# A change to a kernel

A Trainium2 kernel in raw Bass. Each change is traced through the code before it is run; then its result is given, and at the end why.

## The inputs

The reference program's inputs, by name, type and shape:

~~~text
x: float32 [2, 512, 128]
ctx_1024: float32 [2, 77, 128]
L0_xattn_W_q: float32 [128, 1024]
L0_xattn_W_kv: float32 [128, 2048]
L0_xattn_W_out: float32 [1024, 128]
L0_xattn_ln_gamma: float32 [128]
L0_xattn_ln_beta: float32 [128]
L0_ffn_Wg: float32 [128, 8]
L0_ffn_bg: float32 [8]
L0_ffn_W1: float32 [8, 128, 512]
L0_ffn_b1: float32 [8, 512]
L0_ffn_W3: float32 [8, 128, 512]
L0_ffn_b3: float32 [8, 512]
L0_ffn_W2: float32 [8, 512, 128]
L0_ffn_b2: float32 [8, 128]
~~~

## The kernel

This version passes the check below. Parts that the changes do not touch are left out, as marked.

~~~python
from contextlib import ExitStack
import concourse.bass as bass
from concourse import mybir
F32 = mybir.dt.float32
F32R = mybir.dt.float32r
ALU = mybir.AluOpType
ACT = mybir.ActivationFunctionType
AX = mybir.AxisListType
P = 128
BANK = 512
EPS = 1e-5
HALF_ROOT = -0.5
E_BASE = 2.718281828459045
def build(nc, x, ctx_in, w_q, w_kv, w_out, gamma, beta, w_g, b_g, w_1, b_1, w_3, b_3, w_2, b_2, out):
    B, S, D = x.shape
    M = ctx_in.shape[1]
    INNER = w_q.shape[1]
    DH = 64
    H = INNER // DH
    PAIRS = H // 2
    E = w_1.shape[0]
    FF = w_1.shape[2]
    FC = FF // P
    T = B * S // P
    TB = S // P
    HM = H * M
    CH = -(-HM // P)
    N = B * S
    SCALE = DH ** -0.5
    assert D == P and TB * P == BANK and E == 8
    ctx = ExitStack()
    with ctx:
        def sb(name, shape, dt=F32):
            return ctx.enter_context(nc.sbuf_tensor(name, shape, dt))
        def sem(name):
            return ctx.enter_context(nc.semaphore(name))
        psum = ctx.enter_context(nc.psum_tensor("psum", [P, 8, BANK], F32))
        ident = sb("ident", [P, P])
# ... lines 39 to 47 left out
        VECS = 2 * E * FC + E + 2
# ... lines 49 to 51 left out
        b2T = vecs[:, 2 * E * FC:2 * E * FC + E]
# ... lines 53 to 60 left out
        voT = sb("voT", [P, B, HM])
        vo = sb("vo", [P, B, CH, P])
# ... lines 63 to 65 left out
        xn = sb("xn", [P, T, P])
        xnT = sb("xnT", [P, T, P])
        xn_hi = sb("xn_hi", [P, T, P], F32R)
        xn_lo = sb("xn_lo", [P, T, P], F32R)
        NP_ = 4
# ... lines 71 to 74 left out
        x2 = sb("x2", [P, T, P])
# ... lines 76 to 82 left out
        cmp_a = sb("cmp_a", [P, TB * E, E])
        cmp_b = sb("cmp_b", [P, TB * E, E])
# ... lines 85 to 89 left out
        combT = sb("combT", [E, N])
        comb_dram = nc.dram_tensor("comb_scratch", [E, N], F32, kind="Internal")
# ... lines 92 to 96 left out
        HB = 4
        old_prob = prob[:, :, :].rearrange("p n c -> p (n c)")
        silu, h, y_c = (old_prob[:, 2 * BANK * i:2 * BANK * (i + 1)].rearrange("p (n c) -> p n c", n=2) for i in range(3))
        h_hi, h_lo = (g[:, :, :].rearrange("p b c -> p (b c)")[:, 0:HB * BANK].rearrange("p (n c) -> p n c", n=HB)
                      for g in (g_hi, g_lo))
        acc = sb("acc", [P, 2, BANK])
# ... lines 103 to 113 left out
        xn_ok = [sem(f"xn_ok{n}") for n in range(3)]
# ... lines 115 to 120 left out
        st_mm = sem("st_mm")
        st_free = sem("st_free")
# ... lines 123 to 127 left out
        r_dve = sem("r_dve")
# ... lines 129 to 131 left out
        cb_first = [sem(f"cb_first{b}") for b in range(B)]
# ... lines 133 to 144 left out
        y_used = sem("y_used")
# ... lines 146 to 151 left out
        PER = BANK // (B * M)
        kv_groups = [range(i, min(i + PER, PAIRS)) for i in range(0, PAIRS, PER)]
        h_groups = [(par, g) for g in kv_groups for par in range(2)]
        def head_cols(a, par, g):
            return a[:, :, (par * PAIRS + g.start) * M:(par * PAIRS + g.stop) * M]
        def bank_heads(bank, g):
            return bank[:, 0:len(g) * B * M].rearrange("p (b n) -> p b n", b=B)
        plan = [("ctxT", 0)] + [("kT", i) for i in range(len(kv_groups))] + [("wqT", i) for i in range(PAIRS // 4)]
        plan += [("vecs", 0)]
        plan += [("g", 0), ("g", 1), ("xnT", 0)] + [("g", i) for i in range(2, len(h_groups))] + [("xnT", 1)]
        xn_tiles = [range(0, 1), range(1, TB), range(TB, T)]
        emptied_by = {"ctxT": "a", "vecs": "a", "wqT": "a", "kT": "a", "g": "ad", "xnT": "a"}
        PB = 8
        def empties(n, who):
            return sum(who in emptied_by[k] for k, _ in plan[:n + 1])
        place = {key: n for n, key in enumerate(plan)}
        LEAD = 4
        LAG_T = 3
        ORDER = [(j // 2, j % 2) for j in range(2 * FC)]
        FIRST_ORDER = [(0, 0), (1, 0), (2, 0), (3, 0), (2, 1), (3, 1), (0, 1), (1, 1)]
        LAST_ORDER = [(0, 0), (0, 1), (1, 0), (1, 1), (2, 0), (3, 0), (2, 1), (3, 1)]
        assert FC == 4
        FIRST_SPLIT = [2, 3, 0, 1]
        def order_of(e):
            return {0: FIRST_ORDER, E - 1: LAST_ORDER}.get(e, ORDER) if isinstance(e, int) else ORDER
        def split_count(e, c):
            return FIRST_SPLIT.index(c) + 1 if isinstance(e, int) and e == 0 else FC * e + (c + 1)
        def split_in(parts, tokens_part, e, c):
            if isinstance(e, int) and e == 0 and c < 2:
                return tokens_part[:, 3 * c:3 * c + 3, :]
            return parts[:, c, :, :]
        halves = [range(0, TB), range(TB, T)]
        norms = [halves[0], halves[0], halves[1], halves[1], halves[0], range(TB, T - 1), range(T - 1, T)]
        normed_by = [sum(len(g) for g in norms[:n + 1]) for n in range(len(norms))]
        vo_groups = [(b, range(i, min(i + 4, CH))) for b in range(B) for i in range(0, CH, 4)]
        stage = [("vT", i) for i in range(len(kv_groups))] + [("voT", i) for i in range(len(h_groups))]
        stage += [("xnT", 2)]
        stage += [("vo", i) for i in range(len(vo_groups))]
        pt_groups = [range(i, min(i + 4, CH)) for i in range(0, CH, 4)]
        for t in range(T):
            stage += [("pT", t, i) for i in range(len(pt_groups))] + ([("logits", 0)] if t == T - 2 else []) + [("y", t)]
            if t == T - 3:
                stage += [("xfT", 0)]
        stage += [("xfT", 1), ("logits", 1), ("combT", 0), ("combT", 1)]
        slot = {key: n for n, key in enumerate(stage)}
        def stage_bank(key):
            return psum[:, 7 - slot[key] % 2, :]
        def rows(c):
            return min(P, HM - c * P)
        RANKED = 2 + 2 * TB
        block = ctx.enter_context(nc.Block())
        @block.sync
        def _(sp):
            x_v = x.rearrange("b (t p) d -> p (b t) d", p=P)
            sp.dma_start(x_sb[:, 0:TB, :], x_v[:, 0:TB, :]).then_inc(ld["x0"], 16)
            sp.dma_start(wkv_sb[:, 0:INNER], w_kv[:, 0:INNER]).then_inc(ld["wk"], 16)
            row = 0
            for src in (b_1.rearrange("e (c p) -> (e c) p", p=P), b_3.rearrange("e (c p) -> (e c) p", p=P), b_2[:, :],
                        gamma.rearrange("(o p) -> o p", o=1), beta.rearrange("(o p) -> o p", o=1)):
                sp.dma_start(vec_rows[row:row + src.shape[0], :], src).then_inc(ld["vecs"], 16)
                row += src.shape[0]
            sp.dma_start(wkv_sb[:, INNER:2 * INNER], w_kv[:, INNER:2 * INNER]).then_inc(ld["wv"], 16)
            sp.dma_start(wout_sb[:, :, :], w_out.rearrange("(c p) d -> p c d", p=P)).then_inc(ld["wout"], 16)
            sp.dma_start(wg_sb[:, :], w_g[:, :]).then_inc(ld["router"], 16)
            sp.dma_start(bg_sb[:, :], b_g.partition_broadcast(P)).then_inc(ld["router"], 16)
            def load_expert(e):
                for c in range(FC):
                    cols = slice(c * P, (c + 1) * P)
                    if not isinstance(e, int) or e > 0:
                        sp.wait_ge(w_split, split_count(e - 1, c))
                    sp.dma_start(w_raw[:, c, 0, :], w_1[bass.ds(e, 1), :, cols].rearrange("a k n -> (a k) n")).then_inc(raw_ok[c], 16)
                    sp.dma_start(w_raw[:, c, 1, :], w_3[bass.ds(e, 1), :, cols].rearrange("a k n -> (a k) n")).then_inc(raw_ok[c], 16)
                    sp.dma_start(w_raw[:, c, 2, :], w_2[bass.ds(e, 1), cols, :].rearrange("a k n -> (a k) n")).then_inc(raw_ok[c], 16)
            load_expert(0)
            load_expert(1)
            for b in range(B):
                half = slice(b * BANK, (b + 1) * BANK)
                sp.wait_ge(st_free, slot[("combT", b)] + 1)
                sp.dma_start(comb_dram[:, half], combT[:, half]).then_inc(comb_st, 16)
                sp.wait_ge(comb_st, 16 * (b + 1))
                for e in range(E):
                    sp.dma_start(cb[:, e, half], comb_dram[e:e + 1, half].partition_broadcast(P)).then_inc(cb_ok if e else cb_first[b], 16)
            with sp.Fori(2, E) as e:
                load_expert(e)
            out_v = out.rearrange("b (t p) d -> p (b t) d", p=P)
            for b in range(B):
                sp.wait_ge(o_ok, b + 1)
                sp.dma_start(out_v[:, b * TB:(b + 1) * TB, :], xn[:, b * TB:(b + 1) * TB, :]).then_inc(stored, 16)
            sp.wait_ge(stored, 16 * B)
        @block.gpsimd
        def _(pool):
            pool.memset(ident[:, :], 0.0).then_inc(ident_z, 1)
            pool.wait_ge(ident_z, 1)
            pool.affine_select(out=ident[:, :], in_=ident[:, :], compare_op=ALU.not_equal, fill=1.0,
                               base=0, pattern=[[-1, P]], channel_multiplier=1).then_inc(ident_ok, 1)
            pool.memset(neg_half[:, :], HALF_ROOT).then_inc(const_ok, 1)
            pool.memset(lower[:, :, :], 1.0).then_inc(const_ok, 1)
            pool.wait_ge(const_ok, 2)
            pool.affine_select(out=lower[:, :, :], in_=lower[:, :, :], compare_op=ALU.is_gt, fill=0.0,
                               base=0, pattern=[[1, E], [-1, E]], channel_multiplier=0).then_inc(const_ok, 1)
            pool.memset(euler[:, :, :], E_BASE).then_inc(const_ok, 1)
            pool.memset(acc[:, :, :], 0.0).then_inc(acc_z, 1)
            def rstd_step(n):
                tiles = slice(norms[n].start, norms[n].stop)
                pool.wait_ge(ln_mv, normed_by[n])
                pool.tensor_scalar(rstd[:, tiles], mv[:, tiles, 1], EPS, None, ALU.add).then_inc(ln_pool, 1)
                pool.wait_ge(ln_pool, 2 * n + 1)
                pool.tensor_tensor(rstd[:, tiles], rstd[:, tiles], neg_half[:, tiles], ALU.pow).then_inc(ln_pool, 1)
            for n in range(4):
                rstd_step(n)
            second = slice(TB, T)
            pool.wait_ge(st_free, slot[("xnT", 2)] + 1)
            pool.tensor_tensor(xn_lo[:, second, :], xnT[:, second, :], xn_hi[:, second, :].bitcast(F32),
                               ALU.subtract).then_inc(xn_ok[2], 1)
            def lo_part(e, c):
                pool.wait_ge(hi_w, split_count(e, c))
                pool.tensor_tensor(split_in(w_lo, xn_lo, e, c), w_raw[:, c, :, :], split_in(w_hi, xn_hi, e, c).bitcast(F32),
                                   ALU.subtract).then_inc(w_split, 1)
            def add_x(t):
                pool.wait_ge(st_free, slot[("y", t)] + 1)
                pool.tensor_tensor(x2[:, t, :], x_sb[:, t, :], xf[:, t, :], ALU.add).then_inc(x2_ok, 1)
            for t in range(T):
                if t >= LAG_T:
                    add_x(t - LAG_T)
                if t - LAG_T == TB - 1:
                    rstd_step(4)
                if 4 <= t < 6:
                    lo_part(0, FIRST_SPLIT[t - 4])
                pool.wait_ge(s_rcp, t + 1)
                pool.tensor_tensor(prob[:, t % NP_, :].rearrange("p (h m) -> p h m", h=H),
                                   prob[:, t % NP_, :].rearrange("p (h m) -> p h m", h=H),
                                   rowsum[:, t, :].rearrange("p (h o) -> p h o", o=1).broadcast_to([P, H, M]),
                                   ALU.mult).then_inc(s_norm, 1)
            lo_part(0, FIRST_SPLIT[2])
            for t in range(T - LAG_T, T - 1):
                add_x(t)
            rstd_step(5)
            lo_part(0, FIRST_SPLIT[3])
            add_x(T - 1)
            rstd_step(6)
            lo_part(1, 0)
            pool.wait_ge(r_pr, 2)
            pool.tensor_tensor(expo[1][:, :, :], euler[:, :, :], expo[1][:, :, :], ALU.pow).then_inc(r_exp1, 1)
            pool.wait_ge(acc_z, 1)
            pool.sem_inc(acc_ok, 2)
            def accumulate(e, halves=range(B)):
                for b in halves:
                    pool.wait_ge(y_used, 2 * e + (b + 3))
                    pool.wait_ge(acc_ok, 2 * e + (b + 1))
                    pool.tensor_tensor(acc[:, b, :], acc[:, b, :], y_c[:, b, :], ALU.add).then_inc(acc_ok, 1)
            for c in range(1, FC // 2):
                lo_part(1, c)
# ... lines 304 to 314 left out
        def _(act):
# ... lines 316 to 318 left out
            def empty_xnT(n, bank):
                tiles = slice(xn_tiles[n].start, xn_tiles[n].stop)
                for dst in (xn_hi, xnT):
                    ins = act.activation(dst[:, tiles, :], bank[:, 0:len(xn_tiles[n]) * P].rearrange("p (a d) -> p a d", d=P),
                                         ACT.Identity, scale=gamma_sb, bias=beta_sb)
                return ins
# ... lines 325 to 345 left out
            def logits_of(b):
                return stage_bank(("logits", b))[:, 0:TB * E].rearrange("p (t e) -> p t e", e=E)
            def w_hi_part(e, c):
                act.wait_ge(raw_ok[c], 48 * e + 48)
                if isinstance(e, int) and e == 0:
                    if c < 2:
                        act.wait_ge(s_mm, T)
                elif not isinstance(e, int) or e > 1 or c >= 2:
                    act.wait_ge(g2_ok, HB + 2 * FC * e + (2 * c + 2 - 2 * FC))
                act.activation(split_in(w_hi, xn_hi, e, c), w_raw[:, c, :, :], ACT.Copy).then_inc(hi_w, 1)
            def empty_stage(key, dst, src):
                act.wait_ge(st_mm, slot[key] + 1)
                act.activation(dst, src, ACT.Copy).then_inc(st_free, 1)
            def empty_xfT(b):
                half = slice(b * BANK, (b + 1) * BANK)
                act.wait_ge(st_mm, slot[("xfT", b)] + 1)
                act.activation(xf_hi[:, half], stage_bank(("xfT", b)), ACT.Copy).then_inc(xf_hi_ok, 1)
                act.activation(xfT[:, half], stage_bank(("xfT", b)), ACT.Copy).then_inc(st_free, 1)
            def exps(t):
                act.wait_ge(s_sub, t + 1)
                act.activation(prob[:, t % NP_, :], prob[:, t % NP_, :], ACT.Exp).then_inc(s_exp, 1)
# ... lines 367 to 369 left out
            exps(0)
            for i, (par, g) in enumerate(h_groups):
                act.wait_ge(st_mm, slot[("voT", i)] + 1)
                act.activation(head_cols(voT, par, g), bank_heads(stage_bank(("voT", i)), g), ACT.Copy).then_inc(st_free, 1)
                if i == 3:
                    exps(1)
            def empty_chunks(key, g, dst):
                full = [c for c in g if rows(c) == P]
                src = stage_bank(key).rearrange("p (a d) -> p a d", d=P)
                ins = act.activation(dst[:, full[0]:full[-1] + 1, :], src[:, 0:len(full), :], ACT.Copy)
                if len(full) < len(g):
                    c = g[-1]
                    ins = act.activation(dst[0:rows(c), c, :], src[0:rows(c), len(full), :], ACT.Copy)
                ins.then_inc(st_free, 1)
            act.wait_ge(st_mm, slot[("xnT", 2)] + 1)
            empty_xnT(2, stage_bank(("xnT", 2))).then_inc(st_free, 1)
            for i, (b, g) in enumerate(vo_groups):
                act.wait_ge(st_mm, slot[("vo", i)] + 1)
                empty_chunks(("vo", i), g, vo[:, b])
            exps(2)
            for t in range(T):
                for i, g in enumerate(pt_groups):
                    act.wait_ge(st_mm, slot[("pT", t, i)] + 1)
                    if i == 0 and t >= 2:
                        act.wait_ge(st_mm, slot[("y", t - 2)] + 1)
                    empty_chunks(("pT", t, i), g, probT[:, t % 2])
                if t == T - 2:
                    empty_stage(("logits", 0), lg[:, :, :], logits_of(0))
                if t < T - 1:
                    empty_stage(("y", t), xf[:, t, :], stage_bank(("y", t))[:, 0:P])
                if t + LAG_T < T:
                    exps(t + LAG_T)
                if t == T - 3:
                    empty_xfT(0)
                if t in (1, 2, 5, 6):
                    w_hi_part(0, FIRST_SPLIT[{1: 0, 2: 1, 5: 2, 6: 3}[t]])
                if t == T - 2:
                    act.wait_ge(r_pr, 1)
                    act.activation(pr[:, :, :], pr[:, :, :], ACT.Exp).then_inc(r_act, 1)
                    act.wait_ge(r_act, 1)
                    act.preload_act_table(ACT.Silu)
            def experts(e, first, last):
                if not first:
                    hi_part(2 * FC * e - 1, (2 * FC - 1) % HB)
                act.activation(b1_now[:, :], b13T[:, 0, bass.ds(FC * e, FC)], ACT.Copy).then_inc(b1_ok, 1)
                for j, (c, _) in enumerate(order_of(e)):
                    u = 2 * FC * e + j
                    act.wait_ge(g1a, u + 1)
                    act.wait_ge(gate_ok, u + 1)
                    if j == 0:
                        act.wait_ge(b1_ok, e + 1)
                    act.activation(silu[:, j % 2, :], psum[:, j % 2, :], ACT.Silu,
                                   bias=b1_now[:, c:c + 1]).then_inc(silu_ok, 1)
                    if first and j == 0:
                        empty_stage(("y", T - 1), xf[:, T - 1, :], stage_bank(("y", T - 1))[:, 0:P])
                    if first and j == 2:
                        empty_xfT(1)
                    if j > 0:
                        hi_part(u - 1, (j - 1) % HB)
                    if first and j == 3:
                        empty_stage(("logits", 1), logit[1][:, :, :], logits_of(1))
                    elif first and j == 6:
                        empty_combT(0)
                    if first and j in (3, 5):
                        w_hi_part(1, j // 2 - 1)
                    elif j in (1, 3) and not first:
                        w_hi_part(e, FC // 2 + j // 2)
                    elif j in (5, 7) and not first and not last:
                        w_hi_part(e + 1, j // 2 - FC // 2)
            def empty_combT(b):
                empty_stage(("combT", b), combT[:, b * BANK:(b + 1) * BANK], stage_bank(("combT", b))[0:E, :])
            def hi_part(u, slot_h):
                act.wait_ge(gate_ok, u + 3)
                act.wait_ge(g2_ok, u + 1)
                act.activation(h_hi[:, slot_h, :], h[:, slot_h % 2, :], ACT.Copy).then_inc(hhi_ok, 1)
# ... lines 445 to 451 left out
        def _(dve):
            def copy_bank(n, kind, i):
                bank = psum[:, n % PB, :]
                dve.wait_ge(pre_mm, n + 1)
                par, g = h_groups[i]
                dve.wait_ge(pre_act, empties(n, "a"))
                dve.scalar_tensor_tensor(
                    out=head_cols(g_lo, par, g), in0=bank_heads(bank, g), scalar=SCALE,
                    in1=head_cols(g_hi, par, g).bitcast(F32), op0=ALU.mult, op1=ALU.subtract).then_inc(pre_dve, 1)
            stat = [0]
            def ln_stats(src, tiles):
                for t in tiles:
                    dve.bn_stats(stats[:, t, :], src[:, t, :]).then_inc(ln_stat, 1)
                    stat[0] += 1
                for k, t in enumerate(tiles):
                    dve.wait_ge(ln_stat, stat[0] - len(tiles) + k + 1)
                    dve.bn_aggr(mv[:, t, :], stats[:, t, :]).then_inc(ln_mv, 1)
            def ln_apply(n, src, dst):
                dve.wait_ge(ln_pool, 2 * n + 2)
                for t in norms[n]:
                    dve.tensor_scalar(dst[:, t, :], src[:, t, :], mv[:, t, 0:1], rstd[:, t:t + 1],
                                      ALU.subtract, ALU.mult).then_inc(ln_out, 1)
            dve.wait_ge(ld["x0"], 16)
            ln_stats(x_sb, halves[0])
# ... lines 476 to 482 left out
            for n, (kind, i) in enumerate(plan):
                if kind == "g":
                    copy_bank(n, kind, i)
                elif kind == "xnT":
# ... lines 487 to 491 left out
                    dve.tensor_tensor(xn_lo[:, tiles, :], xnT[:, tiles, :], xn_hi[:, tiles, :].bitcast(F32),
                                      ALU.subtract).then_inc(xn_ok[i], 1)
            def scores(t):
                return psum[:, 3 * (t % 2):3 * (t % 2) + 3, :].rearrange("p a n -> p (a n)")[:, 0:HM].rearrange("p (h m) -> p h m", h=H)
            def heads(t):
                return prob[:, t % NP_, :].rearrange("p (h m) -> p h m", h=H)
            chain = [0]
            def sums(t):
                dve.wait_ge(s_exp, t + 1)
                dve.tensor_reduce(rowsum[:, t, :], heads(t), AX.X, ALU.add).then_inc(s_dve, 1)
                chain[0] += 1
                dve.wait_ge(s_dve, chain[0])
                dve.reciprocal(rowsum[:, t, :], rowsum[:, t, :]).then_inc(s_rcp, 1)
            for t in range(T):
# ... lines 506 to 509 left out
                if t >= NP_:
                    dve.wait_ge(st_mm, slot[("pT", t - NP_, len(pt_groups) - 1)] + 1)
                dve.tensor_tensor(heads(t), scores(t),
                                  negmax[:, t, :].rearrange("p (h o) -> p h o", o=1).broadcast_to([P, H, M]),
# ... lines 514 to 516 left out
                if t - LAG_T - 1 >= 0:
                    dve.wait_ge(x2_ok, t - LAG_T)
                    ln_stats(x2, [t - LAG_T - 1])
                if t >= 1:
# ... lines 521 to 529 left out
            def link(ins):
                ins.then_inc(r_dve, 1)
                route[0] += 1
                dve.wait_ge(r_dve, route[0])
            def over_e(a):
                return a.rearrange("p (t o) -> p t o", o=1).broadcast_to([P, TB, E])
            def xf_lo_part(b):
                half = slice(b * BANK, (b + 1) * BANK)
                dve.wait_ge(xf_hi_ok, b + 1)
                dve.wait_ge(st_free, slot[("xfT", b)] + 1)
                dve.tensor_tensor(xf_lo[:, half], xfT[:, half], xf_hi[:, half].bitcast(F32), ALU.subtract).then_inc(xf_lo_ok, 1)
            def shift_logits(b):
                lgb = logit[b]
                dve.wait_ge(st_free, slot[("logits", b)] + 1)
                link(dve.tensor_tensor(lgb[:, :, :], lgb[:, :, :],
                                       bg_sb[:, :].rearrange("p (o e) -> p o e", o=1).broadcast_to([P, TB, E]), ALU.add))
                link(dve.tensor_reduce(red[:, :], lgb[:, :, :], AX.X, ALU.max))
                dve.tensor_tensor(expo[b][:, :, :], lgb[:, :, :], over_e(red[:, :]), ALU.subtract).then_inc(r_pr, 1)
            def rank_logits(b):
                lgb = logit[b]
                for t in range(TB):
                    other = lgb[:, t, :].rearrange("p (o e) -> p o e", o=1).broadcast_to([P, E, E])
                    me = lgb[:, t, :].rearrange("p (e o) -> p e o", o=1).broadcast_to([P, E, E])
                    dve.tensor_tensor(cmp_a[:, t * E:(t + 1) * E, :], other, me, ALU.is_gt).then_inc(r_dve, 1)
                    dve.tensor_tensor(cmp_b[:, t * E:(t + 1) * E, :], other, me, ALU.is_equal).then_inc(r_dve, 1)
                    route[0] += 2
                dve.wait_ge(r_dve, route[0])
                low4 = lower[:, :, :].rearrange("p e f -> p (e f)").rearrange("p (o n) -> p o n", o=1).broadcast_to([P, TB, E * E])
                b4 = cmp_b[:, :, :].rearrange("p (t e) f -> p t (e f)", t=TB)
                link(dve.tensor_tensor(b4, b4, low4, ALU.mult))
                link(dve.tensor_tensor(cmp_a[:, :, :], cmp_a[:, :, :], cmp_b[:, :, :], ALU.add))
                link(dve.tensor_reduce(rank[:, :, :].rearrange("p t e -> p (t e)"), cmp_a[:, :, :], AX.X, ALU.add))
                link(dve.tensor_scalar(rank[:, :, :], rank[:, :, :], 2.0, None, ALU.is_lt))
            def combine_weights(b):
                prb = expo[b]
                dve.wait_ge(r_exp1 if b else r_act, 1)
                link(dve.tensor_reduce(red[:, :], prb[:, :, :], AX.X, ALU.add))
                link(dve.reciprocal(red[:, :], red[:, :]))
                link(dve.tensor_tensor(prb[:, :, :], prb[:, :, :], over_e(red[:, :]), ALU.mult))
                link(dve.tensor_tensor(prb[:, :, :], prb[:, :, :], rank[:, :, :], ALU.mult))
                link(dve.tensor_reduce(red[:, :], prb[:, :, :], AX.X, ALU.add))
                link(dve.tensor_scalar(red[:, :], red[:, :], 1e-6, None, ALU.add))
                link(dve.reciprocal(red[:, :], red[:, :]))
                dve.tensor_tensor(comb[:, b * TB:(b + 1) * TB, :], prb[:, :, :], over_e(red[:, :]), ALU.mult).then_inc(comb_ok, 1)
            def late_stats(t):
                dve.wait_ge(x2_ok, t + 1)
                ln_stats(x2, [t])
            shift_logits(0)
            xf_lo_part(0)
            late_stats(T - 4)
            late_stats(T - 3)
            rank_logits(0)
            late_stats(T - 2)
            combine_weights(0)
            def lo_part(u, j):
                dve.wait_ge(hhi_ok, u + 1)
                dve.tensor_tensor(h_lo[:, j % HB, :], h[:, j % 2, :], h_hi[:, j % HB, :].bitcast(F32),
                                  ALU.subtract).then_inc(hlo_ok, 1)
            def combine(e, b):
                dve.wait_ge(g2_ok, 2 * FC * e + (HB + 1 + max(j for j, (_, half) in enumerate(order_of(e)) if half == b)))
                dve.wait_ge(acc_ok, 2 * e + (b + 1))
                dve.scalar_tensor_tensor(out=y_c[:, b, :], in0=psum[:, 4 + b, :], scalar=b2T[:, bass.ds(e, 1)],
                                         in1=cb[:, bass.ds(e, 1), b * BANK:(b + 1) * BANK].rearrange("p a n -> p (a n)"),
                                         op0=ALU.add, op1=ALU.mult).then_inc(y_used, 1)
            def gate(e, j, c):
                u = 2 * FC * e + j
                if not isinstance(u, int) or u >= 2:
                    dve.wait_ge(hlo_ok, u - 1)
                dve.wait_ge(g1b, u + 1)
                dve.wait_ge(silu_ok, u + 1)
                dve.scalar_tensor_tensor(out=h[:, j % 2, :], in0=psum[:, 2 + j % 2, :],
                                         scalar=b13T[:, 1, bass.ds(FC * e + c, 1)], in1=silu[:, j % 2, :],
                                         op0=ALU.add, op1=ALU.mult).then_inc(gate_ok, 1)
            def finish_norm():
                ln_apply(5, x2, xf)
                late_stats(T - 1)
                ln_apply(6, x2, xf)
            def experts(e, first):
                between = {0: finish_norm, 2: lambda: xf_lo_part(1), 3: lambda: shift_logits(1),
                           4: lambda: rank_logits(1), 7: lambda: combine_weights(1)} if first else {}
                for j, (c, _) in enumerate(order_of(e)):
                    gate(e, j, c)
                    if j > 0 or not first:
                        lo_part(2 * FC * e + j - 1, (j - 1) % HB)
                    if j in between:
                        between[j]()
                    if 0 < j <= B and not first:
                        if isinstance(e, int) and e == 1:
                            dve.wait_ge(cb_first[j - 1], 16)
                        combine(e - 1, j - 1)
            experts(0, True)
            experts(1, False)
            dve.wait_ge(cb_ok, 16 * (E - 1) * B)
            with dve.Fori(2, E - 1) as e:
                experts(e, False)
            experts(E - 1, False)
            lo_part(2 * FC * E - 1, (2 * FC - 1) % HB)
            for b in range(B):
                combine(E - 1, b)
            dve.wait_ge(y_used, 2 * E + 2)
            dve.tensor_tensor(acc[:, 1, :], acc[:, 1, :], y_c[:, 1, :], ALU.add).then_inc(acc_last, 1)
            for b in range(B):
                dve.wait_ge(o_mm, b + 1)
                half = slice(b * TB, (b + 1) * TB)
                dve.tensor_tensor(xn[:, half, :], x2[:, half, :], psum[:, 6 + b, :].rearrange("p (t d) -> p t d", d=P),
                                  ALU.add).then_inc(o_ok, 1)
        @block.tensor
        def _(pe):
            def mm3(dst, w_h, w_l, m_h, m_l):
                pe.matmul(dst, w_h, m_h, start=True, stop=False)
                pe.matmul(dst, w_l, m_h, start=False, stop=False)
                return pe.matmul(dst, w_h, m_l, start=False, stop=True)
            def open_pre(n):
                if n >= PB:
                    for who, s in (("a", pre_act), ("d", pre_dve)):
                        if who in emptied_by[plan[n - PB][0]]:
                            pe.wait_ge(s, empties(n - PB, who))
                return psum[:, n % PB, :]
            def both_parities(banks, g, done, left, right):
                for k, pair in enumerate(g):
                    for par in range(2):
                        r = slice(DH * par, DH * par + DH)
                        ins = pe.matmul(bank_heads(banks[par], g)[:, :, k * M:(k + 1) * M], left[r, pair, :],
                                        right[r, pair, :].rearrange("p (b m) -> p b m", b=B),
                                        start=True, stop=True)
                        if k == len(g) - 1:
                            ins.then_inc(done, 1)
            def tokens_T(n, bank):
                pe.wait_ge(ln_out, 2 * TB * (n // 2 + 1))
                for k, t in enumerate(xn_tiles[n]):
                    ins = pe.transpose(bank[:, k * P:(k + 1) * P], xn[:, t, :], ident[:, :])
                return ins
            pe.wait_ge(ident_ok, 1)
            def warm_up(n):
                for k in range(n):
                    pe.transpose(psum[:, PB - 1, 0:P], ident[:, :], ident[:, :])
# ... lines 666 to 701 left out
            def score_mm(t):
                b = t // TB
                for n, tiles in enumerate(xn_tiles):
                    if t == tiles.start:
                        pe.wait_ge(xn_ok[n], 1)
                if t >= 2:
                    pe.wait_ge(s_sub, t - 1)
                for k in range(3):
                    cols = slice(k * BANK, min((k + 1) * BANK, HM))
                    ins = mm3(psum[:, 3 * (t % 2) + k, 0:cols.stop - cols.start], xn_hi[:, t, :], xn_lo[:, t, :],
                              g_hi[:, b, cols], g_lo[:, b, cols])
                ins.then_inc(s_mm, 1)
            def open_stage(key):
                if slot[key] >= 2:
                    pe.wait_ge(st_free, slot[key] - 1)
                return stage_bank(key)
            def value_T(i):
                bank = open_stage(("vT", i))
                for k, pair in enumerate(kv_groups[i]):
                    ins = pe.matmul(bank[:, k * B * M:(k + 1) * B * M],
                                    wkv_sb[:, INNER + pair * P:INNER + (pair + 1) * P], ctxT[:, :], start=True, stop=True)
                ins.then_inc(st_mm, 1)
            def value_out(i):
                pe.wait_ge(st_free, slot[("vT", i // 2)] + 1)
                both_parities([open_stage(("voT", i)), open_stage(("voT", i + 1))], h_groups[i][1], st_mm, wout_sb, vT)
            def emptied(n):
                pe.wait_ge(pre_act, empties(n, "a"))
                pe.wait_ge(pre_dve, empties(n, "d"))
            pe.wait_ge(ld["wv"], 16)
            emptied(max(n for n in range(len(plan)) if n % PB == 7))
            value_T(0)
            emptied(place[("g", len(h_groups) - 1)])
            score_mm(0)
            emptied(len(plan) - 1)
            for i in range(1, len(kv_groups)):
                value_T(i)
            score_mm(1)
            pe.wait_ge(ld["wout"], 16)
            value_out(0)
            score_mm(2)
            for i in range(2, len(h_groups), 2):
                value_out(i)
            tokens_T(2, open_stage(("xnT", 2))).then_inc(st_mm, 1)
            for t in range(3, LEAD):
                score_mm(t)
            pe.wait_ge(st_free, slot[("voT", len(h_groups) - 1)] + 1)
            for i, (b, g) in enumerate(vo_groups):
                bank = open_stage(("vo", i))
                for k, c in enumerate(g):
                    ins = pe.transpose(bank[0:rows(c), k * P:(k + 1) * P], voT[:, b, c * P:c * P + rows(c)], ident[:, :])
                ins.then_inc(st_mm, 1)
            def router_mm(kind, b):
                bank = open_stage((kind, b))
                if kind == "xfT":
                    pe.wait_ge(ln_out, 2 * T + TB * (b + 1))
                elif kind == "logits":
                    pe.wait_ge(st_free, slot[("xfT", b)] + 1)
                else:
                    pe.wait_ge(comb_ok, b + 1)
                for k in range(TB):
                    t = TB * b + k
                    if kind == "xfT":
                        ins = pe.transpose(bank[:, k * P:(k + 1) * P], xf[:, t, :], ident[:, :])
                    elif kind == "logits":
                        ins = pe.matmul(bank[:, k * E:(k + 1) * E], xfT[:, t * P:(t + 1) * P], wg_sb[:, :],
                                        start=True, stop=True)
                    else:
                        ins = pe.transpose(bank[0:E, k * P:(k + 1) * P], comb[:, t, :], ident[:, :])
                ins.then_inc(st_mm, 1)
            pe.wait_ge(ld["router"], 32)
            LAG = 3
            def up(e, j):
                c, b = order_of(e)[j]
                w_h, w_l = split_in(w_hi, xn_hi, e, c), split_in(w_lo, xn_lo, e, c)
                u = 2 * FC * e + j
                half = slice(b * BANK, (b + 1) * BANK)
                pe.wait_ge(w_split, split_count(e, c))
                pe.wait_ge(gate_ok, u + 1)
                mm3(psum[:, j % 2, :], w_h[:, 0, :], w_l[:, 0, :], xf_hi[:, half], xf_lo[:, half]).then_inc(g1a, 1)
                mm3(psum[:, 2 + j % 2, :], w_h[:, 1, :], w_l[:, 1, :], xf_hi[:, half], xf_lo[:, half]).then_inc(g1b, 1)
            def down(e, j):
                order = order_of(e)
                c, b = order[j]
                w_h, w_l = split_in(w_hi, xn_hi, e, c), split_in(w_lo, xn_lo, e, c)
                mine = [k for k, (_, half) in enumerate(order) if half == b]
                u = 2 * FC * e + j
                pe.wait_ge(hlo_ok, u + 1)
                if j == mine[0]:
                    pe.wait_ge(y_used, 2 * e + (b + 1))
                dst = psum[:, 4 + b, :]
                pe.matmul(dst, w_h[:, 2, :], h_hi[:, j % HB, :], start=(j == mine[0]), stop=False)
                pe.matmul(dst, w_l[:, 2, :], h_hi[:, j % HB, :], start=False, stop=False)
                pe.matmul(dst, w_h[:, 2, :], h_lo[:, j % HB, :], start=False, stop=(j == mine[-1])).then_inc(g2_ok, 1)
            def steady(e):
                for j in range(2 * FC):
                    k = j + LAG
                    up(e + k // (2 * FC), k % (2 * FC)) if k >= 2 * FC else up(e, k)
                    down(e, j)
            pe.wait_ge(ld["router"], 32)
            for t in range(T):
                pe.wait_ge(s_norm, t + 1)
                for i, g in enumerate(pt_groups):
                    if i == len(pt_groups) - 1:
                        if t + LEAD < T:
                            score_mm(t + LEAD)
                        elif t == T - 1:
                            pe.wait_ge(xf_lo_ok, 1)
                            up(0, 0)
                    bank = open_stage(("pT", t, i))
                    for k, c in enumerate(g):
                        ins = pe.transpose(bank[0:rows(c), k * P:(k + 1) * P], prob[:, t % NP_, c * P:c * P + rows(c)], ident[:, :])
                    ins.then_inc(st_mm, 1)
                if t == T - 2:
                    router_mm("logits", 0)
                bank = open_stage(("y", t))
                for c in range(CH):
                    if c % 4 == 0:
                        pe.wait_ge(st_free, slot[("pT", t, c // 4)] + 1)
                    ins = pe.matmul(bank[:, 0:P], probT[0:rows(c), t % 2, c, :], vo[0:rows(c), t // TB, c, :],
                                    start=(c == 0), stop=(c == CH - 1))
                ins.then_inc(st_mm, 1)
                if t == T - 3:
                    router_mm("xfT", 0)
            pe.sem_inc(g2_ok, HB)
            up(0, 1)
            up(0, 2)
            router_mm("xfT", 1)
            for j in range(2 * FC):
                k = j + LAG
                if k == FC:
                    pe.wait_ge(xf_lo_ok, 2)
                up(1, k - 2 * FC) if k >= 2 * FC else up(0, k)
                down(0, j)
                if j == 0:
                    router_mm("logits", 1)
                elif j in (3, 5):
                    router_mm("combT", j // 4)
            with pe.Fori(1, E - 1) as e:
                steady(e)
            for j in range(2 * FC):
                if j + LAG < 2 * FC:
                    up(E - 1, j + LAG)
                down(E - 1, j)
            for b in range(B):
                pe.wait_ge(*((acc_last, 1) if b else (acc_ok, 2 * E + 1)))
                for k in range(TB):
                    ins = pe.transpose(psum[:, 6 + b, k * P:(k + 1) * P], acc[:, b, k * P:(k + 1) * P], ident[:, :])
                ins.then_inc(o_mm, 1)
_INS = ['x', 'ctx_1024', 'L0_xattn_W_q', 'L0_xattn_W_kv', 'L0_xattn_W_out', 'L0_xattn_ln_gamma', 'L0_xattn_ln_beta',
        'L0_ffn_Wg', 'L0_ffn_bg', 'L0_ffn_W1', 'L0_ffn_b1', 'L0_ffn_W3', 'L0_ffn_b3', 'L0_ffn_W2', 'L0_ffn_b2']
_OUTS = [((2, 512, 128), 'float32')]
def kernel(**inputs):
    import numpy as _np
    import concourse.bacc as _bacc
    from concourse import mybir as _mybir
    from concourse.bass_utils import run_bass_kernel_spmd as _run
    nc = _bacc.Bacc("TRN2", target_bir_lowering=False, num_devices=1)
    arrays, args = {}, []
    for name in _INS:
        a = _np.ascontiguousarray(inputs[name])
        arrays[f"in_{name}_dram"] = a
        args.append(nc.dram_tensor(f"in_{name}_dram", a.shape, _mybir.dt.from_np(a.dtype), kind="ExternalInput").ap())
    for i, (shape, dtype) in enumerate(_OUTS):
        dt = _mybir.dt.from_np(_np.dtype(dtype))
        args.append(nc.dram_tensor(f"out_{i}_dram", shape, dt, kind="ExternalOutput").ap())
# ... lines 867 to 871 left out
~~~

## The check

Each version is built for the chip and then run in the instruction-level simulator with its race detector on. The run must end, and the outputs must be finite and agree with the reference within bounds. A version can fail by a data race, a semaphore race, a deadlock, NaN or inf, wrong values, a read of memory that it has not written, or a refusal by the build. The simulator fills memory that was never written with NaN and refuses most reads of bytes that still belong to an earlier tile. The race detector takes semaphore waits and drains, with what follows from them, as order. Queue order serves between TensorE's matmuls and transposes, except in the row-tile case below; on another engine it does not order a compute instruction's write after an earlier compute instruction's read, whatever the distance. It also counts as data races, when nothing orders them, two engines on one PSUM bank and 32-partition quadrant, reads included; two matmuls from different row tiles of one tiling mode into one bank and quadrant; and two Pool instructions in which different Q7 cores both read or both write the same 16 partitions, the cores being counted from each operand's start partition. A wait on an engine's compute instruction covers its earlier compute instructions. Most reads of SBUF or PSUM bytes last written under another tensor's name are refused, padding included.

## Change 1, to the kernel above

~~~diff
--- before.py
+++ after.py
@@ -172,6 +172,7 @@
         LAST_ORDER = [(0, 0), (0, 1), (1, 0), (1, 1), (2, 0), (3, 0), (2, 1), (3, 1)]
         assert FC == 4
         FIRST_SPLIT = [2, 3, 0, 1]
+        SPLIT_AT = [2, 3, 4, 5]
         def order_of(e):
             return {0: FIRST_ORDER, E - 1: LAST_ORDER}.get(e, ORDER) if isinstance(e, int) else ORDER
         def split_count(e, c):
@@ -186,14 +187,18 @@
         vo_groups = [(b, range(i, min(i + 4, CH))) for b in range(B) for i in range(0, CH, 4)]
         stage = [("vT", i) for i in range(len(kv_groups))] + [("voT", i) for i in range(len(h_groups))]
         stage += [("xnT", 2)]
-        stage += [("vo", i) for i in range(len(vo_groups))]
         pt_groups = [range(i, min(i + 4, CH)) for i in range(0, CH, 4)]
         for t in range(T):
-            stage += [("pT", t, i) for i in range(len(pt_groups))] + ([("logits", 0)] if t == T - 2 else []) + [("y", t)]
+            stage += [("pT", t, i) for i in range(len(pt_groups))]
+            if t < B:
+                stage += [("vo", i) for i, (b, _) in enumerate(vo_groups) if b == t]
+            stage += ([("logits", 0)] if t == T - 2 else []) + [("y", t)]
             if t == T - 3:
                 stage += [("xfT", 0)]
         stage += [("xfT", 1), ("logits", 1), ("combT", 0), ("combT", 1)]
         slot = {key: n for n, key in enumerate(stage)}
+        def y_bank(e, b):
+            return psum[:, (4 if isinstance(e, int) and e == 0 else 6) + b, :]
         def stage_bank(key):
             return psum[:, 7 - slot[key] % 2, :]
         def rows(c):
@@ -259,10 +264,6 @@
                 pool.tensor_tensor(rstd[:, tiles], rstd[:, tiles], neg_half[:, tiles], ALU.pow).then_inc(ln_pool, 1)
             for n in range(4):
                 rstd_step(n)
-            second = slice(TB, T)
-            pool.wait_ge(st_free, slot[("xnT", 2)] + 1)
-            pool.tensor_tensor(xn_lo[:, second, :], xnT[:, second, :], xn_hi[:, second, :].bitcast(F32),
-                               ALU.subtract).then_inc(xn_ok[2], 1)
             def lo_part(e, c):
                 pool.wait_ge(hi_w, split_count(e, c))
                 pool.tensor_tensor(split_in(w_lo, xn_lo, e, c), w_raw[:, c, :, :], split_in(w_hi, xn_hi, e, c).bitcast(F32),
@@ -282,6 +283,11 @@
                                    prob[:, t % NP_, :].rearrange("p (h m) -> p h m", h=H),
                                    rowsum[:, t, :].rearrange("p (h o) -> p h o", o=1).broadcast_to([P, H, M]),
                                    ALU.mult).then_inc(s_norm, 1)
+                if t == 0:
+                    second = slice(TB, T)
+                    pool.wait_ge(st_free, slot[("xnT", 2)] + 1)
+                    pool.tensor_tensor(xn_lo[:, second, :], xnT[:, second, :], xn_hi[:, second, :].bitcast(F32),
+                                       ALU.subtract).then_inc(xn_ok[2], 1)
             lo_part(0, FIRST_SPLIT[2])
             for t in range(T - LAG_T, T - 1):
                 add_x(t)
@@ -383,9 +389,6 @@
                 ins.then_inc(st_free, 1)
             act.wait_ge(st_mm, slot[("xnT", 2)] + 1)
             empty_xnT(2, stage_bank(("xnT", 2))).then_inc(st_free, 1)
-            for i, (b, g) in enumerate(vo_groups):
-                act.wait_ge(st_mm, slot[("vo", i)] + 1)
-                empty_chunks(("vo", i), g, vo[:, b])
             exps(2)
             for t in range(T):
                 for i, g in enumerate(pt_groups):
@@ -393,16 +396,20 @@
                     if i == 0 and t >= 2:
                         act.wait_ge(st_mm, slot[("y", t - 2)] + 1)
                     empty_chunks(("pT", t, i), g, probT[:, t % 2])
+                for i, (b, g) in enumerate(vo_groups):
+                    if b == t:
+                        act.wait_ge(st_mm, slot[("vo", i)] + 1)
+                        empty_chunks(("vo", i), g, vo[:, b])
+                if t + LAG_T < T:
+                    exps(t + LAG_T)
                 if t == T - 2:
                     empty_stage(("logits", 0), lg[:, :, :], logits_of(0))
                 if t < T - 1:
                     empty_stage(("y", t), xf[:, t, :], stage_bank(("y", t))[:, 0:P])
-                if t + LAG_T < T:
-                    exps(t + LAG_T)
                 if t == T - 3:
                     empty_xfT(0)
-                if t in (1, 2, 5, 6):
-                    w_hi_part(0, FIRST_SPLIT[{1: 0, 2: 1, 5: 2, 6: 3}[t]])
+                if t in SPLIT_AT:
+                    w_hi_part(0, FIRST_SPLIT[SPLIT_AT.index(t)])
                 if t == T - 2:
                     act.wait_ge(r_pr, 1)
                     act.activation(pr[:, :, :], pr[:, :, :], ACT.Exp).then_inc(r_act, 1)
@@ -547,12 +554,11 @@
                 dve.tensor_tensor(expo[b][:, :, :], lgb[:, :, :], over_e(red[:, :]), ALU.subtract).then_inc(r_pr, 1)
             def rank_logits(b):
                 lgb = logit[b]
-                for t in range(TB):
-                    other = lgb[:, t, :].rearrange("p (o e) -> p o e", o=1).broadcast_to([P, E, E])
-                    me = lgb[:, t, :].rearrange("p (e o) -> p e o", o=1).broadcast_to([P, E, E])
-                    dve.tensor_tensor(cmp_a[:, t * E:(t + 1) * E, :], other, me, ALU.is_gt).then_inc(r_dve, 1)
-                    dve.tensor_tensor(cmp_b[:, t * E:(t + 1) * E, :], other, me, ALU.is_equal).then_inc(r_dve, 1)
-                    route[0] += 2
+                other = lgb[:, :, :].rearrange("p t (o e) -> p t o e", o=1).broadcast_to([P, TB, E, E])
+                me = lgb[:, :, :].rearrange("p t (e o) -> p t e o", o=1).broadcast_to([P, TB, E, E])
+                for dst, op in ((cmp_a, ALU.is_gt), (cmp_b, ALU.is_equal)):
+                    dve.tensor_tensor(dst[:, :, :].rearrange("p (t e) f -> p t e f", t=TB), other, me, op).then_inc(r_dve, 1)
+                    route[0] += 1
                 dve.wait_ge(r_dve, route[0])
                 low4 = lower[:, :, :].rearrange("p e f -> p (e f)").rearrange("p (o n) -> p o n", o=1).broadcast_to([P, TB, E * E])
                 b4 = cmp_b[:, :, :].rearrange("p (t e) f -> p t (e f)", t=TB)
@@ -574,8 +580,8 @@
             def late_stats(t):
                 dve.wait_ge(x2_ok, t + 1)
                 ln_stats(x2, [t])
+            xf_lo_part(0)
             shift_logits(0)
-            xf_lo_part(0)
             late_stats(T - 4)
             late_stats(T - 3)
             rank_logits(0)
@@ -588,7 +594,7 @@
             def combine(e, b):
                 dve.wait_ge(g2_ok, 2 * FC * e + (HB + 1 + max(j for j, (_, half) in enumerate(order_of(e)) if half == b)))
                 dve.wait_ge(acc_ok, 2 * e + (b + 1))
-                dve.scalar_tensor_tensor(out=y_c[:, b, :], in0=psum[:, 4 + b, :], scalar=b2T[:, bass.ds(e, 1)],
+                dve.scalar_tensor_tensor(out=y_c[:, b, :], in0=y_bank(e, b), scalar=b2T[:, bass.ds(e, 1)],
                                          in1=cb[:, bass.ds(e, 1), b * BANK:(b + 1) * BANK].rearrange("p a n -> p (a n)"),
                                          op0=ALU.add, op1=ALU.mult).then_inc(y_used, 1)
             def gate(e, j, c):
@@ -613,10 +619,11 @@
                         lo_part(2 * FC * e + j - 1, (j - 1) % HB)
                     if j in between:
                         between[j]()
-                    if 0 < j <= B and not first:
-                        if isinstance(e, int) and e == 1:
-                            dve.wait_ge(cb_first[j - 1], 16)
+                    if 0 < j <= B and not (isinstance(e, int) and e < 2):
                         combine(e - 1, j - 1)
+                    if isinstance(e, int) and e == 1 and j in (5, 6):
+                        dve.wait_ge(cb_first[j - 5], 16)
+                        combine(0, j - 5)
             experts(0, True)
             experts(1, False)
             dve.wait_ge(cb_ok, 16 * (E - 1) * B)
@@ -631,7 +638,7 @@
             for b in range(B):
                 dve.wait_ge(o_mm, b + 1)
                 half = slice(b * TB, (b + 1) * TB)
-                dve.tensor_tensor(xn[:, half, :], x2[:, half, :], psum[:, 6 + b, :].rearrange("p (t d) -> p t d", d=P),
+                dve.tensor_tensor(xn[:, half, :], x2[:, half, :], psum[:, 4 + b, :].rearrange("p (t d) -> p t d", d=P),
                                   ALU.add).then_inc(o_ok, 1)
         @block.tensor
         def _(pe):
@@ -744,8 +751,9 @@
             tokens_T(2, open_stage(("xnT", 2))).then_inc(st_mm, 1)
             for t in range(3, LEAD):
                 score_mm(t)
-            pe.wait_ge(st_free, slot[("voT", len(h_groups) - 1)] + 1)
-            for i, (b, g) in enumerate(vo_groups):
+            def value_chunks(i):
+                b, g = vo_groups[i]
+                pe.wait_ge(st_free, slot[("voT", len(h_groups) - 1)] + 1)
                 bank = open_stage(("vo", i))
                 for k, c in enumerate(g):
                     ins = pe.transpose(bank[0:rows(c), k * P:(k + 1) * P], voT[:, b, c * P:c * P + rows(c)], ident[:, :])
@@ -786,9 +794,11 @@
                 mine = [k for k, (_, half) in enumerate(order) if half == b]
                 u = 2 * FC * e + j
                 pe.wait_ge(hlo_ok, u + 1)
-                if j == mine[0]:
+                if j == mine[0] and isinstance(e, int) and e < 2:
+                    pe.wait_ge(*((y_used, b + 1) if e == 0 else (st_free, slot[("combT", B - 1)] + 1)))
+                elif j == mine[0]:
                     pe.wait_ge(y_used, 2 * e + (b + 1))
-                dst = psum[:, 4 + b, :]
+                dst = y_bank(e, b)
                 pe.matmul(dst, w_h[:, 2, :], h_hi[:, j % HB, :], start=(j == mine[0]), stop=False)
                 pe.matmul(dst, w_l[:, 2, :], h_hi[:, j % HB, :], start=False, stop=False)
                 pe.matmul(dst, w_h[:, 2, :], h_lo[:, j % HB, :], start=False, stop=(j == mine[-1])).then_inc(g2_ok, 1)
@@ -811,9 +821,15 @@
                     for k, c in enumerate(g):
                         ins = pe.transpose(bank[0:rows(c), k * P:(k + 1) * P], prob[:, t % NP_, c * P:c * P + rows(c)], ident[:, :])
                     ins.then_inc(st_mm, 1)
+                for i, (b, _) in enumerate(vo_groups):
+                    if b == t:
+                        value_chunks(i)
                 if t == T - 2:
                     router_mm("logits", 0)
                 bank = open_stage(("y", t))
+                for i, (b, g) in enumerate(vo_groups):
+                    if b == t:
+                        pe.wait_ge(st_free, slot[("vo", i)] + 1)
                 for c in range(CH):
                     if c % 4 == 0:
                         pe.wait_ge(st_free, slot[("pT", t, c // 4)] + 1)
@@ -845,7 +861,7 @@
             for b in range(B):
                 pe.wait_ge(*((acc_last, 1) if b else (acc_ok, 2 * E + 1)))
                 for k in range(TB):
-                    ins = pe.transpose(psum[:, 6 + b, k * P:(k + 1) * P], acc[:, b, k * P:(k + 1) * P], ident[:, :])
+                    ins = pe.transpose(psum[:, 4 + b, k * P:(k + 1) * P], acc[:, b, k * P:(k + 1) * P], ident[:, :])
                 ins.then_inc(o_mm, 1)
 _INS = ['x', 'ctx_1024', 'L0_xattn_W_q', 'L0_xattn_W_kv', 'L0_xattn_W_out', 'L0_xattn_ln_gamma', 'L0_xattn_ln_beta',
         'L0_ffn_Wg', 'L0_ffn_bg', 'L0_ffn_W1', 'L0_ffn_b1', 'L0_ffn_W3', 'L0_ffn_b3', 'L0_ffn_W2', 'L0_ffn_b2']
~~~

### Trace

1. The hunks, in order.
 - `SPLIT_AT = [2, 3, 4, 5]`: the t at which ACT runs `w_hi_part(0, ...)`, formerly 1, 2, 5, 6.
 - `stage`: the `vo` entries move into the t loop (t = 0 and 1) between `pT` and `y`. `y_bank(e, b)`: banks 4+b for int e == 0, otherwise 6+b.
 - Pool: the `xn_lo` subtract for tiles 4..7 (`xn_ok[2]`) moves after the t = 0 normalise.
 - ACT: `vo` emptying goes into the loop, `exps(t + LAG_T)` moves ahead of `logits` and `y`, and `SPLIT_AT` is used.
 - DVE: `rank_logits` uses two whole-half compares; `xf_lo_part(0)` goes before `shift_logits(0)`; `combine` reads `y_bank`; expert 0's combine moves from j = 1, 2 to j = 5, 6 of expert 1; the final add reads banks 4+b.
 - PE: `value_chunks` moves into the loop with extra `vo` waits; `down` has a new wait choice and `y_bank`; the output transposes go to banks 4+b.

2. Sizes. B = 2, S = 512, T = 8, TB = 4, E = 8, FC = 4. Scores take three banks, so CH is 9 to 12 under the three-bank layout, with three `pt_groups` and six `vo_groups`.

3. Do the stage slots match on PE and ACT? Slot order at t = 0 is pT, pT, pT, vo0, vo1, vo2, y0. PE issues the pT groups, then `value_chunks(0..2)`, then y; ACT empties in that same order. At t = 1 it is vo3..5. At t = 5, y then xfT 0; at t = 6, logits then y, on both sides. `open_stage` waits for `slot - 1`, the emptying of the stage two slots back, so banks 6 and 7 are reused only when free. Orders agree.

4. Is `vo` written before it is read? y(0) waits `st_free >= slot[("vo", i)] + 1` for i = 0..2, and y(1) does so for 3..5. The b = 1 chunks are first read at t = 4, later on PE. `voT` is read behind the wait on the last voT stage. Closed.

5. Can the later `xn_ok[2]` block? `score_mm(4)` runs in PE iteration 0 at the last pT group and waits for it. Pool needs `s_rcp >= 1`, then `st_free` past xnT 2, which ACT gives before its loop. Neither needs `score_mm(4)`. Closed.

6. Can the moved `exps(t + 3)` block? At t = 2, `exps(5)` waits `s_sub >= 6`. That needs `score_mm(5)` (PE iteration 1), pT(1, last), and DVE iteration 4, whose `x2_ok >= 1` comes from `add_x(0)` at Pool t = 3. None needs y(2) or anything later on ACT. Lines 506-509 and 514-516 are left out, but even a wait for `x2_ok >= 2` is met by `add_x(1)`, which Pool issues at t = 4 ahead of its `lo_part`. Closed on the printed lines.

7. Does the new split schedule race or stall? Pool's `lo_part(0, 2)` at t = 4 waits `hi_w >= 1`, from ACT t = 2, which needs `s_norm` 3; Pool gave that at t = 2. At t = 5 it needs ACT t = 3, hence `s_norm` 4. For c = 0 at ACT t = 4 the destination is `xn_hi[:, 0:3]`, guarded by `act.wait_ge(s_mm, T)`; `score_mm(7)` is in PE iteration 3. The Pool read of `xn_hi[:, 4:8]` is ordered through `xn_ok[2]`, PE and `s_mm`. Closed.

8. Is `rank_logits` legal? Operands are [P, 4, 8, 8], three free dimensions, with zero steps for the broadcasts. Output offset t*64 + e*8 + f matches the old slices. `route[0]` rises by 1 per instruction, 2 in all, and the following wait covers both. `xf_lo_part(0)` has its own waits. Closed.

9. What does `down` wait for in expert 1? The new lines are `if j == mine[0] and isinstance(e, int) and e < 2:` with `(st_free, slot[("combT", B - 1)] + 1)` for e = 1, else `pe.wait_ge(y_used, 2 * e + (b + 1))`. Expert 1 is issued by `with pe.Fori(1, E - 1) as e: steady(e)`, which the diff leaves alone. Its e is a loop value, not a Python int; `order_of` and `load_expert` test `isinstance(e, int)` for exactly this. So the `st_free` branch is never taken for expert 1, and the general branch applies: at e = 1, b = 0 the wait is `y_used >= 3`.

10. Which increment makes `y_used` 3? DVE's last wait is `y_used >= 2 * E + 2` = 18, and the combines give 16, so the count starts from a preset of 2 (its line is left out). A larger preset would leave Pool's `accumulate(0)` wait for 3 without a guard on `combine(0, 0)`, in code that passes. So 3 comes from `combine(0, 0)`.

11. When does DVE issue `combine(0, 0)`? The j = 1, 2 site now excludes int e < 2. The new site is `if isinstance(e, int) and e == 1 and j in (5, 6)`, after `gate(1, 5)`. That gate has u = 13 and waits `g1b >= 14`.

12. How far does `g1b` get? In the expert 0 loop PE issues up to `up(1, 2)`: 8 + 3 = 11. `steady(1)` with j = 0 issues `up(1, 3)`, giving 12, then `down(1, 0)`. ORDER makes `mine[0]` 0 for b = 0, so `down(1, 0)` stops on `y_used >= 3`. `up(1, 4)` and `up(1, 5)` stand behind it in PE's stream. DVE passes at most `gate(1, 3)` and stops at `gate(1, 4)`, which needs `g1b >= 13`. It never reaches j = 5.

13. Could another engine break the cycle? Pool's `accumulate(0)` itself waits for `y_used >= 3` and increments only `acc_ok`. ACT waits on `g1a` for later units. SP feeds `cb_first`, which is not yet the limiting wait. In the old code `combine(0, 0)` followed `gate(1, 1)`, needing only `g1b >= 10`, so the same PE wait was met. The cycle is closed: PE `down(1, 0)` → DVE `combine(0, 0)` → `gate(1, 4)` → PE `up(1, 4)` behind `down(1, 0)`.

14. Remaining places. Down for expert 0 writes banks 4 and 5 and `combine(0, b)` reads the same. Later experts and the DVE loop use 6+b on both engines. The final transposes write 4+b and the add reads 4+b, behind `o_mm`. No earlier fault appears there.

15. Weighing: the stage reorder, `xn_lo` move, split schedule and compares all close. The wait cycle at the first `down` of expert 1 does not depend on timing and comes before any access to banks 6 and 7 by experts. The forecast is a hang in expert 1, with PE at `y_used >= 3` and DVE at `g1b >= 13` or a wait just before it.

Verdict before the run: it deadlocks (chance of passing: 3 in 100).

### Result

The version deadlocked.

~~~text
DeadlockException: Deadlock detected!
simulate(): machine quiescent with 11 timeline(s) still parked — deadlock:
  Core 0: DVE waits for PE, PE waits for DVE.
  The program has branches, so an instruction said to be still to come may never run.
  Core 0: DVE is stuck at I-1100 (EventSemaphore, just before kernel.py:606): g1b (Sem150) is 12 and must be >= 13. PE I-1984 (Matmult, kernel.py:648) adds 1 on each pass of its loop, and PE is stuck in that loop at I-1993; 12 more instructions would add to it.
  Core 0: PE is stuck at I-1993 (Matmult, kernel.py:802): y_used (Sem156) is 2 and must be >= 3. DVE I-1113 (TensorScalarPtr, kernel.py:597) would add 1, but comes 7 instructions after I-1100, where DVE is stuck; 7 more instructions would add to it.
  Core 0: SP is stuck at I-2218 (FusedRegOps, just before kernel.py:227): w_split (Sem147) is 8 and must be >= 9. PL I-282 (TensorTensor, kernel.py:269) adds 1 on each pass of its loop, and PL is stuck in that loop at I-295; 5 more instructions would add to it.
  Core 0: ACT is stuck at I-640 (EventSemaphore, just before kernel.py:428): g1a (Sem149) is 12 and must be >= 13. PE I-1981 (Matmult, kernel.py:648) adds 1 on each pass of its loop, and PE is stuck in that loop at I-1993; 12 more instructions would add to it.
  Core 0: PL is stuck at I-295 (RegisterAlu, just befor
~~~

## Trying a fix

Steps 9 to 13 found it: `y_used` 2 against 3 at PE I-1993, `g1b` 12 against 13 at DVE I-1100. The repair must let the `st_free` branch see expert 1 as a Python int, so it is peeled from PE's loop; `combine(0, b)` stays at j = 5, 6.

~~~diff
--- before.py
+++ after.py
@@ -853,5 +853,6 @@
                 elif j in (3, 5):
                     router_mm("combT", j // 4)
-            with pe.Fori(1, E - 1) as e:
+            steady(1)
+            with pe.Fori(2, E - 1) as e:
                 steady(e)
             for j in range(2 * FC):
~~~

`down(1, 0)` and `down(1, 1)` now wait for the emptied `combT` stage, not `y_used`, so `up(1, 5)` and `up(1, 6)` reach DVE before its late combines. Banks 4 and 5 stay untouched meanwhile. From expert 2 the wait for 5 is met by `combine(1, 0)`. `up(2, 0)` needs Pool past `accumulate(0)`, which both combines allow. The risk lies in ACT's and Pool's left-out lines and in races that the deadlock hid; it seems small. Chance of passing: 90 in 100.

The patched version passed the check.

The pass confirms that expert 1 issued with a Python int ends the cycle, and in the simulator alone. The patch cures the fault and keeps the late combines and the bank split. PE's loop gives up one pass to unrolled code; no part of the change is lost. That `up(2, 0)` waits behind `accumulate(0)` is an inference, since the Pool lines that would show it (304 to 314) are left out. The stage reorder, the split schedule and the compares passed together, none tested alone.

## Why change 1 failed

The rule that decides is the code's own: `isinstance(e, int)` picks the wait while the program is built, and a `Fori` value takes the general branch. Before the change `combine(0, 0)` followed `gate(1, 1)`, whose `up(1, 1)` PE issues ahead of `down(1, 0)`. A chip would hang too, since the cycle lies in the semaphore waits; the Trainium skill's page on debugging hangs names unsatisfiable waits as a cause.

The trace in hindsight. Steps 9 to 13 decided it, and they hold: the loop value misses the int branch, and PE and DVE then wait for each other. Step 10 inferred the preset of 2 because its line is left out; the `y_used` value in the message settles it. Step 6 closed partly beside left-out DVE lines. The message puts PE inside its expert loop, so the reordered stages of steps 3 to 7 did not block; the patched version's pass supports those closings, and those of steps 8 and 14, in the simulator. The trace named no second fault, and the run showed none.

To carry over. When a change picks a wait or a bank by `isinstance(e, int)` and a particular e, check on each engine whether that expert is issued with a Python int or from inside a `Fori`. When a consumer is moved later, recount whether the producer must pass its own wait on that consumer first.
